# Normalising the rows sent to the experts on ScalarE instead of GpSimd, with the semaphore counts and the schedule adjusted

A Trainium2 kernel in raw Bass, reviewed for correctness before it was run.

## The reference

~~~python
import numpy as np
import jax
import jax.numpy as jnp
def _softmax(x, axis=-1):
    return jax.nn.softmax(x, axis=axis)
def _gelu(x):
    return jax.nn.gelu(x, approximate=True)
def _silu(x):
    return jax.nn.silu(x)
def _sigmoid(x):
    return jax.nn.sigmoid(x)
def _layernorm(x, axis=-1, eps=1e-05):
    m = jnp.mean(x, axis=axis, keepdims=True)
    v = jnp.var(x, axis=axis, keepdims=True)
    return (x - m) / jnp.sqrt(v + eps)
def _scatter_add(tgt, idx, src, axis=0):
    return tgt.at[idx].add(src)
def _segment_sum(src, seg, n):
    return jax.ops.segment_sum(src, seg, n)
kernel_name = 'mk_seq_postln_d1_jaxref_r8_889007'
def setup_inputs(seed: int=0):
    np.random.seed(seed)
    _w = jnp.asarray
    def _L0_attn_setup():
        import jax, jax.numpy as jnp
        import numpy as np
        D_MODEL = 128
        N_HEADS = 16
        LAMBDA = 0.5
        EPS = 1e-09
        key = jax.random.key(seed)
        ks = jax.random.split(key, 5)
        B, L, D = (2, 256, D_MODEL)
        scale = 1.0 / np.sqrt(D)
        return {'x': jax.random.normal(ks[0], (B, L, D), dtype=jnp.float32), 'Wq': jax.random.normal(ks[1], (D, D), dtype=jnp.float32) * scale, 'bq': jnp.zeros((D,), dtype=jnp.float32), 'Wk': jax.random.normal(ks[2], (D, D), dtype=jnp.float32) * scale, 'bk': jnp.zeros((D,), dtype=jnp.float32), 'Wv': jax.random.normal(ks[3], (D, D), dtype=jnp.float32) * scale, 'bv': jnp.zeros((D,), dtype=jnp.float32), 'Wo': jax.random.normal(ks[4], (D, D), dtype=jnp.float32) * scale, 'bo': jnp.zeros((D,), dtype=jnp.float32)}
    _L0_attn_in = _L0_attn_setup()
    def _L0_ffn_setup():
        import jax, jax.numpy as jnp
        import numpy as np
        JITTER_EPS = 0.01
        def phi_routing(logits, jitter_eps=JITTER_EPS):
            m, sel = jax.lax.top_k(logits, 2)
            T, E = logits.shape
            m1 = m[:, :1]
            factor1 = jnp.maximum(jnp.abs(logits), m1)
            mask1 = (m1 - logits) / factor1 > 2.0 * jitter_eps
            p1 = jax.nn.softmax(jnp.where(mask1, -jnp.inf, logits), axis=-1)
            mult1 = jnp.take_along_axis(p1, sel[:, :1], axis=-1)
            m2 = m[:, 1:2]
            factor2 = jnp.maximum(jnp.abs(logits), m2)
            mask2 = (m2 - logits) / factor2 > 2.0 * jitter_eps
            drop_top1 = jnp.arange(E)[None, :] == sel[:, :1]
            p2 = jax.nn.softmax(jnp.where(mask2 | drop_top1, -jnp.inf, logits), axis=-1)
            mult2 = jnp.take_along_axis(p2, sel[:, 1:2], axis=-1)
            return (jnp.concatenate([mult1, mult2], axis=-1), sel)
        key = jax.random.key(seed)
        k = jax.random.split(key, 5)
        B, S, H, F, E = (1, 64, 128, 512, 8)
        return {'hidden_states': jax.random.normal(k[0], (B, S, H), jnp.float32), 'gate_w': jax.random.normal(k[1], (E, H), jnp.float32) * 0.02, 'w1': jax.random.normal(k[2], (E, F, H), jnp.float32) * 0.02, 'w2': jax.random.normal(k[3], (E, H, F), jnp.float32) * 0.02, 'w3': jax.random.normal(k[4], (E, F, H), jnp.float32) * 0.02}
    _L0_ffn_in = _L0_ffn_setup()
    _d = {'L0_attn_x': _L0_attn_in['x'], 'L0_attn_Wq': _L0_attn_in['Wq'], 'L0_attn_bq': _L0_attn_in['bq'], 'L0_attn_Wk': _L0_attn_in['Wk'], 'L0_attn_bk': _L0_attn_in['bk'], 'L0_attn_Wv': _L0_attn_in['Wv'], 'L0_attn_bv': _L0_attn_in['bv'], 'L0_attn_Wo': _L0_attn_in['Wo'], 'L0_attn_bo': _L0_attn_in['bo'], 'L0_ffn_gate_w': _L0_ffn_in['gate_w'], 'L0_ffn_w1': _L0_ffn_in['w1'], 'L0_ffn_w2': _L0_ffn_in['w2'], 'L0_ffn_w3': _L0_ffn_in['w3']}
    _x0 = _d['L0_attn_x']
    _d['L0_attn_x'] = jax.random.normal(jax.random.fold_in(jax.random.key(seed), 1), (16, 512, 128), dtype=_x0.dtype)
    del _x0
    return _d
def reference(L0_attn_x, L0_attn_Wq, L0_attn_bq, L0_attn_Wk, L0_attn_bk, L0_attn_Wv, L0_attn_bv, L0_attn_Wo, L0_attn_bo, L0_ffn_gate_w, L0_ffn_w1, L0_ffn_w2, L0_ffn_w3):
    def _L0_attn_ref(x, Wq, bq, Wk, bk, Wv, bv, Wo, bo):
        import jax, jax.numpy as jnp
        import numpy as np
        D_MODEL = 128
        N_HEADS = 16
        LAMBDA = 0.5
        EPS = 1e-09
        B, L, D = x.shape
        H = N_HEADS
        dk = D // H
        def heads(y):
            return y.reshape(B, L, H, dk).transpose(0, 2, 1, 3)
        Q = heads(x @ Wq.T + bq)
        K = heads(x @ Wk.T + bk)
        V = heads(x @ Wv.T + bv)
        scores = jnp.einsum('bhqd,bhkd->bhqk', Q, K) / jnp.sqrt(jnp.float32(dk))
        probs = jax.nn.softmax(scores, axis=-1)
        intervened = probs.at[:, :, :, 0].set(0.0)
        denom = jnp.clip(intervened.sum(axis=-1, keepdims=True), 1e-09, None)
        intervened = intervened / denom
        combined = probs + LAMBDA * (intervened - probs)
        attn_out = jnp.einsum('bhqk,bhkd->bhqd', combined, V)
        attn_out = attn_out.transpose(0, 2, 1, 3).reshape(B, L, D)
        return attn_out @ Wo.T + bo
    def _L0_ffn_ref(hidden_states, gate_w, w1, w2, w3):
        import jax, jax.numpy as jnp
        import numpy as np
        JITTER_EPS = 0.01
        def phi_routing(logits, jitter_eps=JITTER_EPS):
            m, sel = jax.lax.top_k(logits, 2)
            T, E = logits.shape
            m1 = m[:, :1]
            factor1 = jnp.maximum(jnp.abs(logits), m1)
            mask1 = (m1 - logits) / factor1 > 2.0 * jitter_eps
            p1 = jax.nn.softmax(jnp.where(mask1, -jnp.inf, logits), axis=-1)
            mult1 = jnp.take_along_axis(p1, sel[:, :1], axis=-1)
            m2 = m[:, 1:2]
            factor2 = jnp.maximum(jnp.abs(logits), m2)
            mask2 = (m2 - logits) / factor2 > 2.0 * jitter_eps
            drop_top1 = jnp.arange(E)[None, :] == sel[:, :1]
            p2 = jax.nn.softmax(jnp.where(mask2 | drop_top1, -jnp.inf, logits), axis=-1)
            mult2 = jnp.take_along_axis(p2, sel[:, 1:2], axis=-1)
            return (jnp.concatenate([mult1, mult2], axis=-1), sel)
        B, S, H = hidden_states.shape
        E = w1.shape[0]
        x = hidden_states.reshape(-1, H)
        logits = x @ gate_w.T
        routing_weights, selected = phi_routing(logits)
        T = x.shape[0]
        wte = jnp.zeros((T, E), x.dtype).at[jnp.arange(T)[:, None], selected].add(routing_weights)
        out = jnp.zeros_like(x)
        for e in range(E):
            h = jax.nn.silu(x @ w1[e].T) * (x @ w3[e].T)
            out = out + wte[:, e:e + 1] * (h @ w2[e].T)
        return out.reshape(B, S, H)
    x = L0_attn_x
    x = _layernorm(x + _L0_attn_ref(x, L0_attn_Wq, L0_attn_bq, L0_attn_Wk, L0_attn_bk, L0_attn_Wv, L0_attn_bv, L0_attn_Wo, L0_attn_bo), axis=-1)
    x = _layernorm(x + _L0_ffn_ref(x, L0_ffn_gate_w, L0_ffn_w1, L0_ffn_w2, L0_ffn_w3), axis=-1)
    return x
_drawn_inputs = setup_inputs
def setup_inputs(seed=0):
    import zlib
    import numpy as np
    out = dict(_drawn_inputs(seed))
    spreads = {'L0_attn_bq': (0.0, 0.756),
     'L0_attn_bk': (0.0, 0.8),
     'L0_attn_bv': (0.0, 0.1),
     'L0_attn_bo': (0.0, 0.1)}
    factors = {'L0_ffn_gate_w': 3.968, 'L0_ffn_w1': 3.481, 'L0_ffn_w2': 3.463, 'L0_ffn_w3': 3.464}
    for name, (base, spread) in spreads.items():
        noise = np.random.default_rng([zlib.crc32(name.encode()), seed]).standard_normal(out[name].shape)
        drawn = base * np.exp(spread * noise) if base else spread * noise
        out[name] = jnp.asarray(drawn.astype(out[name].dtype))
    for name, factor in factors.items():
        out[name] = (out[name] * factor).astype(out[name].dtype)
    return out
~~~

## The kernel before

This version passed the check below.

Parts that the change does not touch are left out, as marked.

~~~python
from contextlib import ExitStack
import numpy as np
import concourse.bass as bass
from concourse import mybir
P = 128
NB, L, D = 16, 512, 128
NH = 16
DK = D // NH
NT = NB * L
QC = L // P
HG = 4
NG = NH // HG
VW = 32
PARTS = 3
KR = PARTS * PARTS * DK
KPLANES = 2 * PARTS
MB = 3
MR = 2
E, F = 8, 512
FC = F // P
HALVES = 2
TK = HALVES * P
REGION = NT + TK
FULL = 2 * NT // TK - (E - 1)
TILES = FULL + (2 * NT - FULL * TK) // P + E - 1
ROUTED = NB - 3
FIRST = 2 * ROUTED * L // TK - (E - 1)
ROW = 132
SKIP = 1 << 20
IDLE = 24
EPS = 1e-5
JITTER2 = 0.02
SCALE = float(1.0 / np.sqrt(np.float32(DK)))
BIG = 3.0e38
def layer(nc, xT, x, wqT, wkT, wvT, woT, bq, bk, bv, bo, gateT, w1T, w3T, w2T, out):
    f32, bf16, i32 = mybir.dt.float32, mybir.dt.bfloat16, mybir.dt.int32
    ALU, ACT, AXX = mybir.AluOpType, mybir.ActivationFunctionType, mybir.AxisListType.X
    q_parts_d = nc.dram_tensor("q_parts_d", [2, PARTS, DK, NH * L], bf16).ap()
    k_parts_d = nc.dram_tensor("k_parts_d", [2, KPLANES, DK, NH * L], bf16).ap()
    y_d = nc.dram_tensor("y_d", [2 * NT, D], f32).ap()
    rows_d = nc.dram_tensor("rows_d", [E * REGION + E * TK, ROW], f32).ap()
# ... lines 42 to 45 left out
    with ctx:
        def sb(name, shape, dt=f32):
            return ctx.enter_context(nc.sbuf_tensor(name + "_sb", shape, dt))
        def sem(name):
            return ctx.enter_context(nc.semaphore(name))
        regions = [sb(f"region{n}", [P, E * F]) for n in range(4)]
        QS = [regions[n][:, :].bitcast(bf16).rearrange("p (h q) -> p h q", h=NH) for n in (0, 1)]
        KS = [regions[n][:, :].bitcast(bf16).rearrange("p (h q) -> p h q", h=NH) for n in (2, 3)]
        W1, W3, W2 = regions[0], regions[2], regions[1]
        pt_flat = [sb(f"probs{n}", [P, HG * QC * L]) for n in range(2)]
        PT = [t[:, :].rearrange("p (j c q) -> p j c q", j=HG, c=QC) for t in pt_flat]
# ... lines 57 to 71 left out
        QM, KM = ([t[:, n, :] for n in range(MB)] for t in maxima_sb)
        full = [sb(f"full_{n}", [P, L]) for n in "qk"]
        qk_parts = [sb(f"{n}_parts", [P, PARTS, L], bf16) for n in "qk"]
        VE = [sb(f"values{n}", [P, QC, NH, VW]) for n in range(2)]
        notkey0 = sb("notkey0", [P, 1])
        warm = sb("warm", [P, 1])
        rowmax = [sb(f"rowmax{n}", [P, HG * QC]) for n in range(2)]
        negmax = [sb(f"negmax{n}", [HG * QC, P]) for n in range(2)]
        negmax_parts = [sb(f"negmax_parts{n}", [HG * QC, MR, P], bf16) for n in range(2)]
        TN = sb("TN", [P, NG, L // VW, VW])
        recips = sb("recips", [P, 2, NG * QC * HG])
        T1, T2 = (sb(n, [P, NG, L // VW, DK]) for n in ("T1", "T2"))
        attn = sb("attn", [P, L // VW, NG, DK])
        attnT = sb("attnT", [D, L])
        attn_out = sb("attn_out", [P, QC, D + E])
        ysum = sb("ysum", [P, QC, D])
        stats = sb("stats", [P, QC, 6])
        meanvar = sb("meanvar", [P, QC, 2])
        minushalf, rstd = (sb(n, [P, QC]) for n in ("minushalf", "rstd"))
        LL = sb("logits", [P, 2, QC, E])
        rev = sb("rev", [P, QC, E])
        eoff = sb("eoff", [P, E])
        top = sb("top", [P, 2, QC])
        mags = sb("magnitudes", [P, QC, E])
        rank = sb("rank", [P, QC])
        H = sb("H", [P, 2, QC, E])
        Hs = sb("Hs", [P, QC, E])
        place = sb("place", [P, QC, E])
        dist = sb("dist", [P, 2, QC, E])
        absl = sb("absl", [P, QC, E])
        factor = sb("factor", [P, 2, QC, E])
        kept = sb("kept", [P, 2, QC, E])
        expd = sb("expd", [P, 2, QC, E])
        wsum = sb("wsum", [P, 2, QC])
# ... lines 106 to 109 left out
        XE = [sb(f"sent{n}", [P, QC, 2, ROW]) for n in range(2)]
        padrow = sb("padrow", [P, ROW])
        f_meanvar = sb("final_meanvar", [P, 2, QC, 2])
        f_vareps, f_negmean, f_rstd, f_shift = (sb(f"final_{n}", [P, 2, QC])
                                                for n in ("vareps", "negmean", "rstd", "shift"))
        f_stats = sb("final_stats", [P, 2, QC, 6])
        partition = sb("partition", [P, 1])
# ... lines 117 to 119 left out
        def table(words):
            first = table_at[0]
            table_at[0] += words
            return table_words[:, first:table_at[0]]
        expert, row0, woff, tile_step = (table(TILES) for n in range(4))
        cnt, tiles, cum, taken, move, upto, start = (table(E) for n in range(7))
# ... lines 126 to 128 left out
        def psum(name, banks):
            return ctx.enter_context(nc.psum_tensor(name, [P, banks, L], f32))
# ... lines 131 to 135 left out
        RING, YRING = 6, 3
        values_flat = VE[0][:, :, :, :].rearrange("p c h v -> p (c h v)")
        XG = [values_flat[:, n * HALVES * ROW:(n + 1) * HALVES * ROW].rearrange("p (w r) -> p w r", w=HALVES)
              for n in range(RING)]
        parts_flat = [t[:, :, :].rearrange("p t q -> p (t q)").bitcast(f32) for t in qk_parts]
        XGT = [parts_flat[1][:, n * TK:(n + 1) * TK] for n in range(2)]
        XB = [QM[0].bitcast(f32), QM[1].bitcast(f32),
              values_flat[:, RING * HALVES * ROW:RING * HALVES * ROW + TK], parts_flat[1][:, 2 * TK:3 * TK]]
        BRING = len(XB)
        at = 0
        SG = [carve(0, at + n * FC * TK, FC * TK).rearrange("p (c q) -> p c q", c=FC) for n in range(2)]
        at += 2 * FC * TK
        HH = [carve(0, at + n * FC * TK, FC * TK).rearrange("p (c q) -> p c q", c=FC) for n in range(2)]
        at += 2 * FC * TK
        YO = [carve(0, at + n * TK, TK).rearrange("p (w d) -> p w d", w=HALVES) for n in range(YRING)]
        W1T, W3T = ([t[:, :] for t in ts] for ts in (xT_sb, full))
        up_ps, lin_ps = (mx_ps[:, 2 * n:2 * n + 2, :].rearrange("p k (c q) -> p (k c) q", q=TK) for n in range(2))
        xgt_ps, y_ps = ring_ps[0][:, 0, :], ring_ps[1][:, 0, :]
        def tile_by_expert(first, last):
            words = (last - first) * E
            return [parts_flat[0][0:1, n * words:(n + 1) * words].rearrange("p (t e) -> p t e", e=E) for n in range(2)]
        FRING, RRING = 6, 4
# ... lines 158 to 160 left out
        RES = [carve3(2 * FRING + n) for n in range(RRING)]
# ... lines 162 to 201 left out
        UNITS, STEPS = NB * NG, 2 * QC
        PERIODS = range(-3 * NG, NB * NG)
        def is_unit(u):
            return 0 <= u < UNITS
        def is_seq(b):
            return 0 <= b < NB
        BEHIND = {(1, 1): ("px", -2), (1, 3): ("v0", 1), (1, 5): ("v1", 1), (2, 5): ("wo0", -1), (2, 7): ("wo1", -1),
                  (3, 1): ("q", 3), (3, 5): ("k", 3)}
        ONCE = {(-2 * NG, 0): ("gc", 0), (-2 * NG + 1, 0): ("gw", 0)}
        ROUTE = {(0, 0): 0, (0, 2): 1, (0, 4): 2, (1, 4): 3, (2, 0): 4, (2, 4): 5}
# ... lines 212 to 229 left out
        TAIL_RING = {(1, 1): ("px", NB - 2), (4, 0): ("wo0", NB - 1), (4, 1): ("wo1", NB - 1),
                     (15, 1): ("px", NB - 1)}
        TAIL = ring_count
# ... lines 233 to 275 left out
        SPARE, SENT = 16, 16 * 2 * QC
        NORM, LN, RT, SENT_STEPS, OFFS = 6, 2 * QC, 20, QC + 3, QC + 1
        block = ctx.enter_context(nc.Block())
        @block.sync
        def _(sp):
# ... lines 281 to 377 left out
            load_x(NB - 1)
            sp.wait_ge(s_scattered, SPARE + SENT * ROUTED)
            sp.wait_ge(s_tab_done, 1)
            sp.wait_ge(s_pv_ready, UNITS - NG)
# ... lines 382 to 400 left out
            for t in range(TILES):
# ... lines 402 to 405 left out
                elif t == FIRST:
                    sp.wait_ge(s_scattered, SPARE + SENT * NB)
                    sp.wait_ge(s_pad, 16 * E)
                    sp.wait_ge(s_tab_done, 3)
# ... lines 410 to 435 left out
        def _(pe):
            def ring_bank(*what):
                n = ring_at[what]
                if n >= 3:
                    pe.wait_ge(s_ring_done, n - 2 if n < TAIL else n)
                return bank_of(n)
            def maxima(u, c):
# ... lines 443 to 614 left out
        def _(act):
            for dst, src in ((bq_sb, bq), (bk_sb, bk)):
                nc.scalar.dma_start(dst[:, :], src).then_inc(s_biases_qk, 16)
            act.wait_ge(s_pool_const, 1)
            nc.scalar.activation(warm[:, :], ones[:, 0:1], ACT.Identity).then_inc(s_warm, 1)
            act.wait_ge(s_biases_qk, 16 * 2)
            def ring_bank(*what):
                act.wait_ge(s_ring_ready, ring_at[what] + 1)
                return bank_of(ring_at[what])
            def exp_chunk(u, i):
                if i == 0 and u >= 2:
                    act.wait_ge(s_pv_ready, u - 1)
                nc.scalar.activation(PT[u % 2][:, i // QC, i % QC, :], ring_bank("st", u, i),
                                     ACT.Exp, scale=SCALE).then_inc(s_ring_done, 1)
            def negmax_rows(u):
                if u >= 2:
                    act.wait_ge(s_m_split, u - 1)
                nc.scalar.activation(negmax[u % 2][:, :], ring_bank("mT", u)[0:HG * QC, 0:P], ACT.Copy)\
                  .then_inc(s_ring_done, 1)
            def behind(name, b):
                if name == "gc":
                    act.wait_ge(s_weights, s_weights_last)
                    nc.scalar.activation(wog_sb[:, 0:D], wo_sb[:, :], ACT.Copy, scale=0.5).then_inc(s_woh, 1)
                bank = ring_bank(name, b)
                if name in ("q", "k"):
                    which = int(name == "k")
                    if b > 0:
                        act.wait_ge(*split_done(b - 1, which))
                    done = nc.scalar.activation(full[which][:, :], bank, ACT.Identity, bias=(bq_sb, bk_sb)[which][:, 0:1])
                elif name == "gc":
                    nc.scalar.activation(wvg_sb[:, D:D + E], bank[:, 0:E], ACT.Copy)
                    done = nc.scalar.activation(ysum[:, 0:2, :], bank[:, P:3 * P].rearrange("p (n d) -> p n d", n=2), ACT.Copy)
                elif name == "gw":
                    nc.scalar.activation(wog_sb[:, D:D + E], bank[:, 0:E], ACT.Copy)
                    done = nc.scalar.activation(bog_sb[:, :], bank[:, E:2 * E], ACT.Copy)
                elif name in ("v0", "v1"):
                    chunks = slice(QC // 2 * int(name[1:]), QC // 2 * (int(name[1:]) + 1))
                    if b == 0:
                        act.wait_ge(s_const_dve, 10)
                    if b >= 2:
                        act.wait_ge(s_pv_ready, NG * (b - 1))
                    if b >= 3:
                        act.wait_ge(s_pre, 2 * (b - 2))
                    rows = bank[:, 0:QC // 2 * (D + E)].rearrange("p (c d) -> p c d", c=QC // 2)
                    nc.scalar.activation(xgate[b % 3][:, chunks, :], rows[:, :, D:D + E], ACT.Copy)
                    done = nc.scalar.activation(VE[b % 2][:, chunks, :, DK:2 * DK],
                                                rows[:, :, 0:D].rearrange("p c (h d) -> p c h d", h=NH), ACT.Copy)
                elif name in ("wo0", "wo1"):
                    chunks = slice(QC // 2 * int(name[2:]), QC // 2 * (int(name[2:]) + 1))
                    if b > 0:
                        act.wait_ge(s_ysum, b)
                        act.wait_ge(s_pre, 2 * b)
                    done = nc.scalar.activation(attn_out[:, chunks, :], bank[:, 0:QC // 2 * (D + E)]
                                                .rearrange("p (c d) -> p c d", c=QC // 2), ACT.Copy)
# ... lines 669 to 672 left out
            def load_first_queries(u):
                act.wait_ge(*stored(0, 0))
                act.wait_ge(s_ones, 1)
                if u < MB:
                    for j in range(HG):
                        nc.scalar.dma_start(maxima_rows(QM, u, j), maxima_queries(u, j)).then_inc(maxima_in(u)[0], 16)
                nc.scalar.dma_start(score_rows(QS[0], u), score_queries(0, u)).then_inc(qk_loaded(u)[0], 16)
            def magnitudes(b):
                act.wait_ge(s_logits, b + 1)
                if b > 0:
                    act.wait_ge(s_rt, RT * b)
                nc.scalar.activation(mags[:, :, :], LL[:, 0, :, :], ACT.Abs).then_inc(s_mags, 1)
            def routing_exp(b):
                act.wait_ge(s_rt, RT * b + 8)
                nc.scalar.activation(expd[:, :, :, :], dist[:, :, :, :], ACT.Exp, scale=-1.0).then_inc(s_expd, 1)
            for p in PERIODS:
                b, g = divmod(p, NG)
                for k in range(STEPS):
                    if is_unit(p):
                        exp_chunk(p, 2 * k)
                        exp_chunk(p, 2 * k + 1)
                    if k == 1 and is_unit(p + 1):
                        negmax_rows(p + 1)
                    if (p, k) in ONCE:
                        behind(*ONCE[p, k])
                        if ONCE[p, k] == ("gw", 0):
                            for u in (0, 1):
                                load_first_queries(u)
                    if (g, k) in BEHIND:
                        name, off = BEHIND[g, k]
                        if is_seq(b + off):
                            behind(name, b + off)
                            if (name, b + off) == ("v1", 0):
                                for u in (2, 3):
                                    load_first_queries(u)
                    if (g, k) == (0, 2) and is_seq(b - 2):
                        magnitudes(b - 2)
                    if (g, k) == (0, 6) and is_seq(b - 2):
                        routing_exp(b - 2)
            def copy_weights(t):
                if t >= 2:
                    act.wait_ge(s_lin, t - 1)
                if t == FIRST:
                    act.wait_ge(s_tab_done, 3)
                expert = act.value_load(woff_i[0:1, t:t + 1], min_val=0, max_val=(E - 1) * F)
                for to, held in ((W1T, W1), (W3T, W3)):
                    nc.scalar.activation(to[t % 2], held[:, bass.ds(expert, F)], ACT.Copy, scale=2.0)\
                      .then_inc(s_w_copied, 1)
            def small_tile_in(t):
                act.wait_ge(s_xgt_ready, t - FULL + 1)
                n = P * halves(t)
                nc.scalar.activation(XGT[t % 2][:, 0:n], xgt_ps[:, TK * (t % 2):TK * (t % 2) + n], ACT.Copy)\
                  .then_inc(s_xgt, 1)
            act.wait_ge(s_tab_done, 1)
            act.wait_ge(s_w13, 16 * 2 * NG)
            act.wait_ge(*split_done(NB - 1, 1))
            copy_weights(0)
            for t in range(TILES):
                if is_tile(t + 1):
                    copy_weights(t + 1)
                act.wait_ge(s_up, t + 1)
                if t == 0:
                    act.wait_ge(s_pv_ready, UNITS - 1)
                n = P * halves(t)
                nc.scalar.activation(SG[t % 2][:, :, 0:n], up_ps[:, :, 0:n], ACT.Silu).then_inc(s_silu, 1)
                if FULL <= t + 1 < TILES:
                    small_tile_in(t + 1)
                if t in (0, 10):
                    magnitudes(NB - 2 if t == 0 else NB - 1)
                if t in (1, 13):
                    routing_exp(NB - 2 if t == 1 else NB - 1)
                for place in range(2):
                    if (t, place) in TAIL_RING:
                        behind(*TAIL_RING[t, place])
            for b in range(NB):
                act.wait_ge(s_f_rstd, 3 * (b + 1))
                if b >= RRING:
                    act.wait_ge(s_f_stored[b % RRING], 16 * (b // RRING))
                for c in range(QC):
                    last = nc.scalar.activation(RES[b % RRING][:, c, :], sum_ps[b % 4][:, P * c:P * (c + 1)], ACT.Identity,
                                                scale=f_rstd[:, b % 2, c:c + 1], bias=f_shift[:, b % 2, c:c + 1])
                last.then_inc(s_f_norm, 1)
        @block.vector
        def _(dve):
            V = nc.vector
# ... lines 758 to 764 left out
            def clear(n):
# ... lines 766 to 768 left out
                cst(V.tensor_scalar(VE[n][:, 0, :, 2 * DK + 1], VE[n][:, 0, :, 2 * DK + 1], notkey0[:, 0:1],
                                    None, ALU.mult))
                cst(V.memset(XE[n][:, :, :, :], 0.0))
            dve.wait_ge(s_const, 1)
            clear(0)
# ... lines 774 to 776 left out
            dve.wait_ge(s_k0_step, 1)
            V.tensor_tensor(exact[:, :], exact[:, :], parts[:, 0, :], ALU.subtract).then_inc(s_k0_step, 1)
            dve.wait_ge(s_k0_step, 2)
            V.tensor_copy(parts[:, 1, :], exact[:, :]).then_inc(s_k0_step, 1)
            dve.wait_ge(s_k0_step, 3)
            V.tensor_tensor(parts[:, 2, :], exact[:, :], parts[:, 1, :], ALU.subtract).then_inc(s_k0_split, 1)
            V.memset(regions[3][64:P, :], two_ones).then_inc(s_ones, 1)
            clear(1)
            def maxima(u, c):
                n = QC * u + c
                if c == 0 and u >= 2:
                    dve.wait_ge(s_ring_ready, ring_at["mT", u - 2] + 1)
                dve.wait_ge(s_mx_ready, n + 1)
                V.tensor_reduce(rowmax[u % 2][:, :].rearrange("p (j c) -> p j c", c=QC)[:, :, c], mx_ps[:, :, :], axis=AXX,
                                op=ALU.max, negate=True).then_inc(s_mx_done, 1)
            def sums_by_query(u):
                b, g = divmod(u, NG)
                if g == 0 and b > 0:
                    dve.wait_ge(s_norm, NORM * (b - 1) + 5)
                dve.wait_ge(s_pv_ready, u + 1)
                V.transpose(TN[:, g, :, :].rearrange("p c v -> p (c v)"), acc_ps[:, 0, :]).then_inc(s_acc_drained, 1)
            SUMS = TN[:, :, :, :].rearrange("p g c v -> p (g c) v")
            z, z2 = SUMS[:, :, 2 * DK], SUMS[:, :, 2 * DK + 1]
            r1, r2 = recips[:, 0, :], recips[:, 1, :]
            def reciprocals(b, which):
                if which == 0:
                    dve.wait_ge(s_acc_drained, NG * (b + 1))
                    V.scalar_tensor_tensor(out=r2, in0=z, scalar=1e-9, in1=z2, op0=ALU.mult, op1=ALU.max)\
                     .then_inc(s_norm, 1)
                    V.reciprocal(r1, z).then_inc(s_norm, 1)
                else:
                    dve.wait_ge(s_norm, NORM * b + 1)
                    V.reciprocal(r2, r2).then_inc(s_norm, 1)
            def attn_to_rows(b):
                dve.wait_ge(s_norm, NORM * (b + 1))
                if b > 0:
                    dve.wait_ge(s_ring_ready, ring_at["wo1", b - 1] + 1)
                V.transpose(attnT[:, :], attn[:, :, :, :].rearrange("p c g d -> p (c g d)")).then_inc(s_at, 1)
            def ln_stats(b):
                dve.wait_ge(s_ysum, b + 1)
                for c in range(QC):
                    V.bn_stats(stats[:, c, :], ysum[:, c, :]).then_inc(s_ln, 1)
            def ln_moments(b):
                if b > 0:
                    dve.wait_ge(s_sent_step, SENT_STEPS * (b - 1) + QC)
                for c in range(QC):
                    dve.wait_ge(s_ln, LN * b + c + QC)
                    V.bn_aggr(meanvar[:, c, :], stats[:, c, :]).then_inc(s_ln, 1)
            H1, H2 = H[:, 0, :, :], H[:, 1, :, :]
            L1, L2 = LL[:, 0, :, :], LL[:, 1, :, :]
            def per_chunk(x):
                return x.unsqueeze(2).to_broadcast([P, QC, E])
            def per_choice(x):
                return x.unsqueeze(1).to_broadcast([P, 2, QC, E])
            def route(rb, part):
                par = rb % 2
                def rt(n):
                    dve.wait_ge(s_rt, RT * rb + n)
                def best(s, step):
                    V.tensor_reduce(top[:, s, :], LL[:, s, :, :], axis=AXX, op=ALU.max).then_inc(s_rt, 1)
                    rt(step + 1)
                    V.scalar_tensor_tensor(out=dist[:, s, :, :], in0=LL[:, s, :, :], scalar=-1.0,
                                           in1=per_chunk(top[:, s, :]), op0=ALU.mult, op1=ALU.add).then_inc(s_rt, 1)
                def first_of_best(s, step):
                    rt(step)
                    V.scalar_tensor_tensor(out=absl[:, :, :], in0=dist[:, s, :, :], scalar=0.0, in1=rev[:, :, :],
                                           op0=ALU.is_equal, op1=ALU.mult).then_inc(s_rt, 1)
                    rt(step + 1)
                    V.tensor_reduce(rank[:, :], absl[:, :, :], axis=AXX, op=ALU.max).then_inc(s_rt, 1)
# ... lines 846 to 849 left out
                elif part == 1:
# ... lines 851 to 853 left out
                    V.scalar_tensor_tensor(out=L2, in0=H1, scalar=-BIG, in1=L1,
                                           op0=ALU.mult, op1=ALU.add).then_inc(s_rt, 1)
                    rt(6)
                    best(1, 6)
# ... lines 858 to 863 left out
                elif part == 3:
# ... lines 865 to 868 left out
                    V.scalar_tensor_tensor(out=kept[:, :, :, :], in0=factor[:, :, :, :], scalar=JITTER2,
                                           in1=dist[:, :, :, :], op0=ALU.mult, op1=ALU.is_ge).then_inc(s_rt, 1)
                elif part == 4:
                    rt(14)
                    dve.wait_ge(s_expd, rb + 1)
                    V.tensor_tensor(factor[:, :, :, :], kept[:, :, :, :], expd[:, :, :, :], ALU.mult)\
                     .then_inc(s_rt, 1)
                    rt(15)
                    V.tensor_reduce(wsum[:, :, :], factor[:, :, :, :], axis=AXX, op=ALU.add).then_inc(s_rt, 1)
                    rt(16)
                    if is_seq(rb - 2):
                        dve.wait_ge(s_scattered, SPARE + SENT * (rb - 1))
                    V.reciprocal(XE[par][:, :, :, D + 1].rearrange("p c s -> p s c"), wsum[:, :, :])\
                     .then_inc(s_rt, 1)
                else:
                    dve.wait_ge(s_offs, OFFS * (rb + 1))
                    V.tensor_tensor(place[:, :, :], prefix[:, 0, :, :], offs[:, 0:QC, :], ALU.add).then_inc(s_rt, 1)
                    rt(18)
                    V.tensor_tensor(factor[:, :, :, :], H[:, :, :, :], per_choice(place[:, :, :]), ALU.mult)\
                     .then_inc(s_rt, 1)
                    rt(19)
# ... lines 890 to 895 left out
            def whole_tiles(n, rows):
                tb(V.tensor_copy(tabi[:, :], n))
                tb(V.tensor_scalar(tabi[:, :], tabi[:, :], rows.bit_length() - 1, None, ALU.logical_shift_right))
                tb(V.tensor_copy(tiles, tabi[:, :]))
            def running_sum():
                of, into = padded[:, 0, :], padded[:, 1, :]
                tb(V.tensor_copy(of[:, E:2 * E], tiles))
                for shift in (1, 2):
                    tb(V.tensor_tensor(into[:, E:2 * E], of[:, E:2 * E], of[:, E - shift:2 * E - shift], ALU.add))
                    of, into = into, of
                tb(V.tensor_tensor(cum, of[:, E:2 * E], of[:, E - 4:2 * E - 4], ALU.add))
            def tile_places(first, last):
                ge, gn = tile_by_expert(first, last)
                which = slice(first, last)
# ... lines 910 to 919 left out
                tb(V.tensor_reduce(no, gn, axis=AXX, op=ALU.add))
            def tile_rows(first, last, rows):
                which = slice(first, last)
                no = tile_step[:, 0:last - first]
# ... lines 924 to 1072 left out
        def _(pool):
            G = nc.gpsimd
# ... lines 1075 to 1084 left out
            cst(G.tensor_scalar(centre[:, :], ident[:, :], -1.0 / D, 2.0, ALU.add, ALU.mult))
            cst(G.memset(minushalf[:, :], -0.5))
            cst(G.iota(rev[:, :, :], pattern=[[0, QC], [-1, E]], base=E, channel_multiplier=0,
                       allow_small_or_imprecise_dtypes=True))
            cst(G.iota(eoff[:, :], pattern=[[REGION // 64, E]], base=0, channel_multiplier=0,
                       allow_small_or_imprecise_dtypes=True))
            cst(G.tensor_scalar(eoff[:, :], eoff[:, :], 64.0, None, ALU.mult))
            cst(G.iota(partition[:, :], pattern=[[0, 1]], base=0, channel_multiplier=1,
                       allow_small_or_imprecise_dtypes=True))
            cst(G.tensor_scalar(notkey0[:, :], partition[:, :], 0.0, None, ALU.is_gt))
            cst(G.iota(dest[:, :, :], pattern=[[NT, 2], [P, QC]], base=0, channel_multiplier=1,
                       allow_small_or_imprecise_dtypes=True))
# ... lines 1097 to 1101 left out
            def split_negmax(u):
# ... lines 1103 to 1107 left out
                G.tensor_tensor(negmax_parts[u % 2][:, 1, :], negmax[u % 2][:, :], negmax_parts[u % 2][:, 0, :],
                                ALU.subtract).then_inc(s_m_split, 1)
            def split_qk(b, which):
                n = split_no(b, which)
# ... lines 1112 to 1116 left out
                pool.wait_ge(s_split_step, 3 * n + 1)
                G.tensor_tensor(exact[:, :], exact[:, :], parts[:, 0, :], ALU.subtract).then_inc(s_split_step, 1)
                pool.wait_ge(s_split_step, 3 * n + 2)
                G.tensor_copy(parts[:, 1, :], exact[:, :]).then_inc(s_split_step, 1)
                pool.wait_ge(s_split_step, 3 * n + 3)
                G.tensor_tensor(parts[:, 2, :], exact[:, :], parts[:, 1, :], ALU.subtract).then_inc(s_split, 1)
            def values_without_key0(b):
                VEb = VE[b % 2]
# ... lines 1125 to 1130 left out
                pool.wait_ge(s_v_step, 3 * b + 1)
                G.tensor_scalar(VEb[:, 0, :, DK:2 * DK], VEb[:, 0, :, 0:DK], notkey0[:, 0:1], None,
                                ALU.mult).then_inc(s_v_step, 1)
                G.tensor_copy(VEb[:, 1:QC, :, DK:2 * DK], VEb[:, 1:QC, :, 0:DK]).then_inc(s_v_step, 1)
            def normalise(b):
                SUMS = TN[:, :, :, :].rearrange("p g c v -> p (g c) v")
# ... lines 1137 to 1140 left out
                pool.wait_ge(s_norm, NORM * b + 3)
                G.tensor_tensor(by_head(T1), SUMS[:, :, 0:DK], per_head(0), ALU.mult).then_inc(s_norm, 1)
                G.tensor_tensor(by_head(T2), SUMS[:, :, DK:2 * DK], per_head(1), ALU.mult).then_inc(s_norm, 1)
                pool.wait_ge(s_norm, NORM * b + 5)
                if b > 0:
# ... lines 1146 to 1151 left out
                    pool.wait_ge(s_weights, s_weights_last)
                G.tensor_tensor(x_sb[:, :, :], x_sb[:, :, :],
                                bo_sb[:, :].unsqueeze(1).to_broadcast([P, QC, D]), ALU.add).then_inc(s_xb, 1)
            def residual(b):
                pool.wait_ge(s_ring_done, ring_at["wo1", b] + 1)
                if b > 0:
                    pool.wait_ge(s_logits, b)
                G.tensor_tensor(pregate[:, :, :], attn_out[:, :, D:D + E], xgate[b % 3][:, :, :], ALU.add)\
                 .then_inc(s_pre, 1)
                pool.wait_ge(s_xb, b + 1)
                if b > 0:
                    pool.wait_ge(s_sent_step, SENT_STEPS * b)
                G.tensor_tensor(ysum[:, :, :], attn_out[:, :, 0:D], x_sb[:, :, :], ALU.add).then_inc(s_ysum, 1)
            def inverse_deviation(b):
                pool.wait_ge(s_ln, LN * (b + 1))
                G.tensor_scalar(rstd[:, :], meanvar[:, :, 1], EPS, 4.0, ALU.add, ALU.mult).then_inc(s_rstd, 1)
                pool.wait_ge(s_rstd, 2 * b + 1)
                pool.wait_ge(s_pre, 2 * b + 1)
                G.tensor_tensor(pregate[:, :, :], pregate[:, :, :],
                                bog_sb[:, :].unsqueeze(1).to_broadcast([P, QC, E]), ALU.add).then_inc(s_pre, 1)
                G.tensor_tensor(rstd[:, :], rstd[:, :], minushalf[:, :], ALU.pow).then_inc(s_rstd, 1)
                pool.wait_ge(s_rstd, 2 * b + 2)
                pool.wait_ge(s_pre, 2 * b + 2)
                if b > 0:
                    pool.wait_ge(s_rt, RT * b)
                    pool.wait_ge(s_mags, b)
                G.tensor_tensor(LL[:, 0, :, :], pregate[:, :, :],
                                rstd[:, :].unsqueeze(2).to_broadcast([P, QC, E]), ALU.mult).then_inc(s_logits, 1)
            def send_x(b):
                pool.wait_ge(s_rstd, 2 * (b + 1))
                if b >= 2:
                    pool.wait_ge(s_scattered, SPARE + SENT * (b - 1))
                first, second = XE[b % 2][:, :, 0, 0:D], XE[b % 2][:, :, 1, 0:D]
                for c in range(QC):
                    G.tensor_scalar(first[:, c, :], ysum[:, c, :], meanvar[:, c, 0:1], rstd[:, c:c + 1],
                                    ALU.subtract, ALU.mult).then_inc(s_sent_step, 1)
                pool.wait_ge(s_sent_step, SENT_STEPS * b + QC)
                G.tensor_copy(second, first).then_inc(s_sent_step, 1)
                G.tensor_copy(XE[b % 2][:, :, :, D].bitcast(i32).rearrange("p c s -> p s c"), dest[:, :, :])\
                 .then_inc(s_sent_step, 1)
                pool.wait_ge(s_sent_step, SENT_STEPS * b + QC + 2)
                G.tensor_scalar(dest[:, :, :], dest[:, :, :], float(L), None, ALU.add).then_inc(s_sent_step, 1)
            def count_rows(b):
                pool.wait_ge(s_ring_done, ring_at["px", b] + 1)
                if b > 0:
                    pool.wait_ge(s_rt, RT * (b - 1) + 18)
                if b == ROUTED + 1:
                    pool.wait_ge(s_tab_done, 1)
                if b > 0:
                    pool.wait_ge(s_offs, OFFS * b)
                G.tensor_copy(offs[:, 0, :], offs[:, QC, :] if b > 0 else eoff[:, :]).then_inc(s_offs, 1)
                for c in range(QC):
                    pool.wait_ge(s_offs, OFFS * b + 1 + c)
                    G.tensor_tensor(offs[:, c + 1, :], offs[:, c, :], prefix[:, 1, c, :], ALU.add).then_inc(s_offs, 1)
            def scatter(b, s, chunks=range(QC)):
                pool.wait_ge(s_rt, RT * (b + 1))
                pool.wait_ge(s_sent_step, SENT_STEPS * (b + 1))
                for c in chunks:
                    G.indirect_dma_start(rows_d, bass.IndirectOffsetOnAxis(ap=pos[b % 2][:, s, c:c + 1], axis=0),
                                         XE[b % 2][:, c, s, :], None).then_inc(s_scattered, 16)
            r = E * REGION
            G.dma_start(rows_d[r:r + E * TK, :].rearrange("(e p) w -> p e w", p=P),
                        padrow[:, :].unsqueeze(1).to_broadcast([P, E * HALVES, ROW])).then_inc(s_scattered, 16)
            for p in PERIODS:
                b, g = divmod(p, NG)
                if is_unit(p + 1):
                    split_negmax(p + 1)
                if g == 3 and is_seq(b - 1):
                    inverse_deviation(b - 1)
                if g == 0:
                    if is_seq(b - 3):
                        scatter(b - 3, 0)
                    if is_seq(b - 2):
                        pool.wait_ge(s_rt, RT * (b - 2) + 12)
                    if is_seq(b - 1):
                        add_bo(b - 1)
                    if is_seq(b + 2):
                        split_qk(b + 2, 0)
                if g == 1:
                    if is_seq(b - 1):
                        normalise(b - 1)
                    if is_seq(b - 2):
                        count_rows(b - 2)
                    if is_seq(b + 2) and b + 2 > 0:
                        split_qk(b + 2, 1)
                if g == 2:
                    if is_seq(b - 3):
                        scatter(b - 3, 1)
                    if is_seq(b - 1):
                        residual(b - 1)
                    if is_seq(b + 1):
                        values_without_key0(b + 1)
                if g == 3:
                    if is_seq(b - 1):
                        send_x(b - 1)
                    if b == NB - 1:
                        for s in range(2):
                            scatter(b - 2, s)
            def chunk(n):
                return n // QC, range(n % QC, n % QC + 1)
            def tail(t):
                b = NB - 1
                if t == 0:
                    add_bo(b)
                elif t == 1:
                    normalise(b)
                elif t == 2:
                    count_rows(b - 1)
                elif t == 5:
                    residual(b)
                elif t == 7:
                    inverse_deviation(b)
                elif t == 17:
                    send_x(b)
                elif t == 18:
                    count_rows(b)
                elif 20 <= t < 20 + 2 * QC:
                    scatter(b, *chunk(t - 20))
                if 6 <= t < 6 + 2 * QC:
                    scatter(b - 1, *chunk(t - 6))
            for t in range(TILES):
                tail(t)
                pool.wait_ge(s_y, t + 1)
                for w in range(halves(t)):
                    G.indirect_dma_start(y_d, bass.IndirectOffsetOnAxis(
                        ap=XG[t % RING][:, w, D:D + 1].bitcast(i32), axis=0), YO[t % YRING][:, w, :], None,
                        bounds_check=2 * NT - 1, oob_is_err=False).then_inc(s_y_out[t % YRING], 16)
            for b in range(NB):
                n = b % 2
                pool.wait_ge(s_f_step, 2 * QC * (b + 1))
                if b >= 2:
                    pool.wait_ge(s_f_norm, b - 1)
                G.tensor_scalar(f_negmean[:, n, :], f_meanvar[:, n, :, 0], -1.0, None, ALU.mult).then_inc(s_f_rstd, 1)
                pool.wait_ge(s_f_vareps, b + 1)
                G.tensor_tensor(f_rstd[:, n, :], f_vareps[:, n, :], minushalf[:, :], ALU.pow).then_inc(s_f_rstd, 1)
                pool.wait_ge(s_f_rstd, 3 * b + 2)
                G.tensor_tensor(f_shift[:, n, :], f_negmean[:, n, :], f_rstd[:, n, :], ALU.mult).then_inc(s_f_rstd, 1)
_SHAPES = {
    "xT": (D, NT), "x": (NT, D), "wqT": (D, D), "wkT": (D, D), "wvT": (D, D), "woT": (D, D),
# ... lines 1291 to 1293 left out
def kernel(**inputs):
# ... lines 1295 to 1313 left out
    args = [nc.dram_tensor(k, list(_SHAPES[k]), mybir.dt.float32, kind="ExternalInput").ap() for k in _SHAPES]
    out = nc.dram_tensor("out", [NT, D], mybir.dt.float32, kind="ExternalOutput").ap()
# ... lines 1316 to 1319 left out
~~~

## The change

The first layer norm's output rows, which are scattered to the expert regions, were computed on GpSimd in four `tensor_scalar` calls per sequence. The change moves that work to ScalarE as `ACT.Identity` with a per-partition scale `rstd` and bias `shift` = -mean·rstd, spread over the odd steps of a later period. GpSimd now computes only the small `shift` tile. It then finishes the rows (second copy, destination index) in `finish_sent`, one period later than before, which takes load off GpSimd.

~~~diff
--- before.py
+++ after.py
@@ -86,9 +86,9 @@
         attn_out = sb("attn_out", [P, QC, D + E])
         ysum = sb("ysum", [P, QC, D])
         stats = sb("stats", [P, QC, 6])
         meanvar = sb("meanvar", [P, QC, 2])
-        minushalf, rstd = (sb(n, [P, QC]) for n in ("minushalf", "rstd"))
+        minushalf, rstd, shift = (sb(n, [P, QC]) for n in ("minushalf", "rstd", "shift"))
         LL = sb("logits", [P, 2, QC, E])
         rev = sb("rev", [P, QC, E])
         eoff = sb("eoff", [P, E])
         top = sb("top", [P, 2, QC])
@@ -684,8 +684,15 @@
                 nc.scalar.activation(mags[:, :, :], LL[:, 0, :, :], ACT.Abs).then_inc(s_mags, 1)
             def routing_exp(b):
                 act.wait_ge(s_rt, RT * b + 8)
                 nc.scalar.activation(expd[:, :, :, :], dist[:, :, :, :], ACT.Exp, scale=-1.0).then_inc(s_expd, 1)
+            def normed_rows(b, c):
+                if c == 0:
+                    act.wait_ge(s_rstd, 4 * (b + 1))
+                    if b >= 2:
+                        act.wait_ge(s_scattered, SPARE + SENT * (b - 1))
+                nc.scalar.activation(XE[b % 2][:, c, 0, 0:D], ysum[:, c, :], ACT.Identity, scale=rstd[:, c:c + 1],
+                                     bias=shift[:, c:c + 1]).then_inc(s_sent_step, 1)
             for p in PERIODS:
                 b, g = divmod(p, NG)
                 for k in range(STEPS):
                     if is_unit(p):
@@ -704,8 +711,10 @@
                             behind(name, b + off)
                             if (name, b + off) == ("v1", 0):
                                 for u in (2, 3):
                                     load_first_queries(u)
+                    if g == 0 and k % 2 == 1 and is_seq(b - 2):
+                        normed_rows(b - 2, k // 2)
                     if (g, k) == (0, 2) and is_seq(b - 2):
                         magnitudes(b - 2)
                     if (g, k) == (0, 6) and is_seq(b - 2):
                         routing_exp(b - 2)
@@ -738,8 +747,11 @@
                 if FULL <= t + 1 < TILES:
                     small_tile_in(t + 1)
                 if t in (0, 10):
                     magnitudes(NB - 2 if t == 0 else NB - 1)
+                if t in (2, 16):
+                    for c in range(QC):
+                        normed_rows(NB - 2 if t == 2 else NB - 1, c)
                 if t in (1, 13):
                     routing_exp(NB - 2 if t == 1 else NB - 1)
                 for place in range(2):
                     if (t, place) in TAIL_RING:
@@ -817,9 +829,9 @@
                 for c in range(QC):
                     V.bn_stats(stats[:, c, :], ysum[:, c, :]).then_inc(s_ln, 1)
             def ln_moments(b):
                 if b > 0:
-                    dve.wait_ge(s_sent_step, SENT_STEPS * (b - 1) + QC)
+                    dve.wait_ge(s_rstd, 4 * b)
                 for c in range(QC):
                     dve.wait_ge(s_ln, LN * b + c + QC)
                     V.bn_aggr(meanvar[:, c, :], stats[:, c, :]).then_inc(s_ln, 1)
             H1, H2 = H[:, 0, :, :], H[:, 1, :, :]
@@ -1163,29 +1175,28 @@
                     pool.wait_ge(s_sent_step, SENT_STEPS * b)
                 G.tensor_tensor(ysum[:, :, :], attn_out[:, :, 0:D], x_sb[:, :, :], ALU.add).then_inc(s_ysum, 1)
             def inverse_deviation(b):
                 pool.wait_ge(s_ln, LN * (b + 1))
+                if b > 0:
+                    pool.wait_ge(s_sent_step, SENT_STEPS * (b - 1) + QC)
                 G.tensor_scalar(rstd[:, :], meanvar[:, :, 1], EPS, 4.0, ALU.add, ALU.mult).then_inc(s_rstd, 1)
-                pool.wait_ge(s_rstd, 2 * b + 1)
+                pool.wait_ge(s_rstd, 4 * b + 1)
                 pool.wait_ge(s_pre, 2 * b + 1)
                 G.tensor_tensor(pregate[:, :, :], pregate[:, :, :],
                                 bog_sb[:, :].unsqueeze(1).to_broadcast([P, QC, E]), ALU.add).then_inc(s_pre, 1)
                 G.tensor_tensor(rstd[:, :], rstd[:, :], minushalf[:, :], ALU.pow).then_inc(s_rstd, 1)
-                pool.wait_ge(s_rstd, 2 * b + 2)
+                pool.wait_ge(s_rstd, 4 * b + 2)
                 pool.wait_ge(s_pre, 2 * b + 2)
                 if b > 0:
                     pool.wait_ge(s_rt, RT * b)
                     pool.wait_ge(s_mags, b)
                 G.tensor_tensor(LL[:, 0, :, :], pregate[:, :, :],
                                 rstd[:, :].unsqueeze(2).to_broadcast([P, QC, E]), ALU.mult).then_inc(s_logits, 1)
-            def send_x(b):
-                pool.wait_ge(s_rstd, 2 * (b + 1))
-                if b >= 2:
-                    pool.wait_ge(s_scattered, SPARE + SENT * (b - 1))
+                G.tensor_tensor(shift[:, :], meanvar[:, :, 0], rstd[:, :], ALU.mult).then_inc(s_rstd, 1)
+                pool.wait_ge(s_rstd, 4 * b + 3)
+                G.tensor_scalar(shift[:, :], shift[:, :], -1.0, None, ALU.mult).then_inc(s_rstd, 1)
+            def finish_sent(b):
                 first, second = XE[b % 2][:, :, 0, 0:D], XE[b % 2][:, :, 1, 0:D]
-                for c in range(QC):
-                    G.tensor_scalar(first[:, c, :], ysum[:, c, :], meanvar[:, c, 0:1], rstd[:, c:c + 1],
-                                    ALU.subtract, ALU.mult).then_inc(s_sent_step, 1)
                 pool.wait_ge(s_sent_step, SENT_STEPS * b + QC)
                 G.tensor_copy(second, first).then_inc(s_sent_step, 1)
                 G.tensor_copy(XE[b % 2][:, :, :, D].bitcast(i32).rearrange("p c s -> p s c"), dest[:, :, :])\
                  .then_inc(s_sent_step, 1)
@@ -1224,8 +1235,10 @@
                     if is_seq(b - 2):
                         pool.wait_ge(s_rt, RT * (b - 2) + 12)
                     if is_seq(b - 1):
                         add_bo(b - 1)
+                    if is_seq(b - 2):
+                        finish_sent(b - 2)
                     if is_seq(b + 2):
                         split_qk(b + 2, 0)
                 if g == 1:
                     if is_seq(b - 1):
@@ -1241,10 +1254,8 @@
                         residual(b - 1)
                     if is_seq(b + 1):
                         values_without_key0(b + 1)
                 if g == 3:
-                    if is_seq(b - 1):
-                        send_x(b - 1)
                     if b == NB - 1:
                         for s in range(2):
                             scatter(b - 2, s)
             def chunk(n):
@@ -1256,14 +1267,16 @@
                 elif t == 1:
                     normalise(b)
                 elif t == 2:
                     count_rows(b - 1)
+                elif t == 4:
+                    finish_sent(b - 1)
                 elif t == 5:
                     residual(b)
                 elif t == 7:
                     inverse_deviation(b)
                 elif t == 17:
-                    send_x(b)
+                    finish_sent(b)
                 elif t == 18:
                     count_rows(b)
                 elif 20 <= t < 20 + 2 * QC:
                     scatter(b, *chunk(t - 20))
~~~

## The check

The check is the build for the chip, then a run in the instruction-level simulator with its race detector on. The run must end, and the outputs must be finite and agree with the reference within bounds. The ways it can end:

A. it passes
B. a data race: two accesses to the same memory (SBUF, PSUM or DRAM) that nothing orders, a PSUM bank conflict among them
C. a semaphore race: a wait that different increments can meet, or an increment or clear that is not ordered with a wait and can change what the wait sees
D. deadlock or hang: instructions wait on each other for ever, whether the build finds the cycle, the simulator stops, or the run times out
E. NaN or inf turns up in an output or on the way
F. wrong values: finite, but they differ from the reference by more than the check allows
G. a read of memory that was never written or still holds another tile's data, or an access out of bounds
H. the build refuses the kernel: no space, an operand or instruction that the hardware rules do not allow, or a check of the builder such as low-precision accumulation
I. the chip stops the program with an error

## The review, before the run

**Counts on `s_rstd`.** Each sequence now adds four: add/mult, pow, shift product, negation. GpSimd waits `4 * b + 1`, `4 * b + 2` and `4 * b + 3`, so each step sees its predecessor. ScalarE waits `4 * (b + 1)` and `ln_moments` waits `4 * b`. The latter covers the last reader of `meanvar`, the shift product, now that the rows no longer read it. Every visible wait was rescaled.

**Counts on `s_sent_step`.** There are still seven per sequence, now four from ScalarE and three from GpSimd. Two engines on this semaphore need an order, since it is waited for at partial counts.
- `finish_sent(b)` waits `7b+4` before its three increments.
- `normed_rows(b+1)` waits for `inverse_deviation(b+1)`. In GpSimd's stream that follows `residual(b+1)`, which waits `SENT_STEPS * (b + 1)`.
- So ScalarE's next four cannot stand in for GpSimd's three. In the tail, `finish_sent(14)` at t=4, `residual(15)` at t=5 and `inverse_deviation(15)` at t=7 keep that order.

**Buffers.**
- `ysum`: `residual(b)` rewrites it only after `7b`, so after ScalarE's reads. ScalarE reads it after the chain `s_ysum`, `s_ln`, `s_rstd`.
- `rstd`, `shift`: rewritten after `SENT_STEPS * (b - 1) + QC`, when all four activations have finished.
- `XE` at start: the DVE memset is covered by ScalarE's earlier `act.wait_ge(s_const_dve, 10)`, assuming the elided `clear` lines bring the total to ten.
- `XE` reuse: ScalarE waits `SPARE + SENT * (b - 1)`. `finish_sent` inherits this through `s_sent_step`.
- DVE's write of column `D + 1` touches different bytes from the new writes.

**Deadlock.** `normed_rows(b-2)` runs at period (b,0), k=1,3,5,7. Its inputs come from GpSimd at (b-1,3) and from scatters issued by (b-1,2).

GpSimd at (b,0) now stalls until ScalarE's k=7, which delays `split_qk(b+2, 0)`. It already waited there for `RT * (b - 2) + 12`. Its next period also opens with `split_negmax`, which needs ScalarE at (b,1), k=1. Visible consumers of that split come later, at (b,3). The SP stream is elided, so a store placed ahead of an urgent load remains a small risk.

In the tail, GpSimd at t=4 waits on ScalarE at t=2, and at t=17 on t=16. ScalarE's inputs there (`s_rstd` 60 and 64, scatters of sequences 12 and 13) are already issued. Sequences 0 to 13 run in the main loop and 14 and 15 in the tail, each once.

**Least trusted: `s_scattered`.** Previously GpSimd itself waited `SPARE + SENT * (b - 1)` in `send_x(b)` before issuing `scatter(b-1, 0)`. Now that scatter is issued at (b+2,0) ahead of `finish_sent(b)`, while ScalarE waits for the same count.

For b=5 the threshold is 16+128·4=528, and up to 592 increments may be issued. Four DMAs of sequence 4 could in principle stand in for late ones of sequence 3. The Trainium skill's DMA page warns against sharing one semaphore among DMAs in flight.

The version that passed already did this in its tail. `scatter(14)` went out at t=6 to 13 with no wait for sequence 13, then `send_x(15)` waited `SPARE + SENT * 14`. DVE's route of sequence 15 waits for the same count. These DMAs share GpSimd's queue, so the check evidently accepts their issue order. The older scatters were also issued two periods earlier.

**Numerics and build.** `ysum·rstd - mean·rstd` equals the old expression up to rounding. The Trainium skill's ScalarE page gives scale and bias as one fused multiply-add, and the final norm already uses this operand form. Routing logits use the unchanged path. `shift` adds 16 bytes per partition of data, and the loop variable `shift` in `running_sum` is local to that function.

Chances: A 0.80, B 0.03, C 0.08, D 0.05, E 0.005, F 0.015, G 0.01, H 0.01, I 0.00.

Forecast: A

## The result

The version failed with a semaphore race.

~~~text
SemaphoreRace: Pool (I-22227) increments semaphore 153:scattered from 144 to 160 and is not ordered after Activation (I-15007)'s wait for it >= 144, which can be met by Pool (I-21866) (incremented it to 16), Pool (I-22109) (incremented it to 32), Pool (I-22112) (incremented it to 48), Pool (I-22115) (incremented it to 64), Pool (I-22118) (incremented it to 80), Pool (I-22177) (incremented it to 96), Pool (I-22180) (incremented it to 112), Pool (I-22183) (incremented it to 128), Pool (I-22186) (incremented it to 144) and also by Pool (I-22109) (incremented it to 32), Pool (I-22112) (incremented it to 48), Pool (I-22115) (incremented it to 64), Pool (I-22118) (incremented it to 80), Pool (I-22177) (incremented it to 96), Pool (I-22180) (incremented it to 112), Pool (I-22183) (incremented it to 128), Pool (I-22186) (incremented it to 144) and this update: on hardware the wait may pass after either.
~~~

## The repair

A later version passed the same check. Against the failing version:

~~~diff
--- before.py
+++ after.py
@@ -682,20 +682,18 @@
                 if b > 0:
                     act.wait_ge(s_rt, RT * b)
                 nc.scalar.activation(mags[:, :, :], LL[:, 0, :, :], ACT.Abs).then_inc(s_mags, 1)
             def routing_exp(b):
                 act.wait_ge(s_rt, RT * b + 8)
                 nc.scalar.activation(expd[:, :, :, :], dist[:, :, :, :], ACT.Exp, scale=-1.0).then_inc(s_expd, 1)
             def normed_rows(b, c):
                 if c == 0:
                     act.wait_ge(s_rstd, 4 * (b + 1))
-                    if b >= 2:
-                        act.wait_ge(s_scattered, SPARE + SENT * (b - 1))
                 nc.scalar.activation(XE[b % 2][:, c, 0, 0:D], ysum[:, c, :], ACT.Identity, scale=rstd[:, c:c + 1],
                                      bias=shift[:, c:c + 1]).then_inc(s_sent_step, 1)
             for p in PERIODS:
                 b, g = divmod(p, NG)
                 for k in range(STEPS):
                     if is_unit(p):
                         exp_chunk(p, 2 * k)
                         exp_chunk(p, 2 * k + 1)
                     if k == 1 and is_unit(p + 1):
@@ -1172,18 +1170,20 @@
                  .then_inc(s_pre, 1)
                 pool.wait_ge(s_xb, b + 1)
                 if b > 0:
                     pool.wait_ge(s_sent_step, SENT_STEPS * b)
                 G.tensor_tensor(ysum[:, :, :], attn_out[:, :, 0:D], x_sb[:, :, :], ALU.add).then_inc(s_ysum, 1)
             def inverse_deviation(b):
                 pool.wait_ge(s_ln, LN * (b + 1))
                 if b > 0:
                     pool.wait_ge(s_sent_step, SENT_STEPS * (b - 1) + QC)
+                if b >= 2:
+                    pool.wait_ge(s_scattered, SPARE + SENT * (b - 1))
                 G.tensor_scalar(rstd[:, :], meanvar[:, :, 1], EPS, 4.0, ALU.add, ALU.mult).then_inc(s_rstd, 1)
                 pool.wait_ge(s_rstd, 4 * b + 1)
                 pool.wait_ge(s_pre, 2 * b + 1)
                 G.tensor_tensor(pregate[:, :, :], pregate[:, :, :],
                                 bog_sb[:, :].unsqueeze(1).to_broadcast([P, QC, E]), ALU.add).then_inc(s_pre, 1)
                 G.tensor_tensor(rstd[:, :], rstd[:, :], minushalf[:, :], ALU.pow).then_inc(s_rstd, 1)
                 pool.wait_ge(s_rstd, 4 * b + 2)
                 pool.wait_ge(s_pre, 2 * b + 2)
                 if b > 0:
~~~

## Which parts matter

Each of these was run through the same check:

- only the part of the repair at lines 691 to 692 (from `if b >= 2:`) of the failing version: failed with a data race ("RaceCondition: Single-core race (core 0) / WRITE(sent0_sb) without proper synchronization with prior op READ(sent0_sb) that updates scattered to 32, but this WRITE only waited on scattered >= 0. The prior op is SDMA packets on SWDGE queue 0 (qPoolDynamic) engines 0,1,2,3,4,5,6,7,8,9,10,11,12,13,14,15 (#1 on engine 0). / Prior Instruction I-22095 :  PL DMACopy out=[dt.float32@rows_d_set:[[132, 69632], [1, 132]]] in=[dt.float32@sent0_sb_set:[[1056, 128], [1, 132]], dt.int32@pos0_sb_set:[[8, 128], [1, 1]], R[Pool_last_index_22093]] queue=qPoolDynamic mode=C")
- only the part of the repair at lines 1181 to 1181 (from `G.tensor_scalar(rstd[:, :], meanvar[:, :, 1], EPS, 4.0, ALU.add, ALU.m`) of the failing version: passed the check

## Why

The race is on the wait that moved to ScalarE in `normed_rows`: `act.wait_ge(s_scattered, SPARE + SENT * (b - 1))`. `SPARE` is 16 and `SENT` is 16·2·4 = 128. The line first runs for b = 2, where the threshold is 144, the value in the message.

The increments can be counted out. The pad DMA takes `s_scattered` to 16 (I-21866). `scatter(0, 0)` issues four DMAs and takes it to 80 (I-22109 to I-22118). `scatter(0, 1)` takes it to 144 (I-22177 to I-22186). The next increment, 144 to 160, is the first chunk of `scatter(1, 0)`, so that is I-22227.

In the failing version `scatter(1, 0)` runs on GpSimd at period (4,0), where `b - 3` is 1. `normed_rows(2, 0)` runs on ScalarE in the same period at k = 1. The scatter's own waits are for `RT * (b + 1)` = 40 and `SENT_STEPS * (b + 1)` = 14. Both concern sequences 0 and 1, and neither depends on ScalarE having passed its wait. `finish_sent(2)`, which does depend on it, comes after the scatter in GpSimd's stream.

So up to thirteen increments of 16 may be outstanding when nine meet the wait. The message gives both sets: the nine intended, or the eight scatters of sequence 0 plus I-22227 without the pad DMA.

Before the change, the wait stood in `send_x(2)` on GpSimd at (3,3). By then `scatter(0, 0)` at (3,0) and `scatter(0, 1)` at (3,2) had been issued and nothing more: exactly 144. Program order put `scatter(1, 0)` behind the wait. The same wait also served to keep later increments away, and that was lost in the move.

The repair adds to `inverse_deviation(b)`, on GpSimd, `if b >= 2:` and `pool.wait_ge(s_scattered, SPARE + SENT * (b - 1))`. For b = 2 this is at (3,3) again. For b up to 14 the count issued there equals the threshold; at b = 14 both are 16 + 128·13 = 1680. ScalarE inherits the order through `act.wait_ge(s_rstd, 4 * (b + 1))`. This is a real order, not a silenced check.

The runs of parts decide the rest. The added wait alone passed, with ScalarE's wait still in place. Removing ScalarE's two lines alone failed with a data race on `sent0_sb`. The scatter that takes the count to 32, first chunk of `scatter(0, 0)`, reads rows that nothing then keeps from being overwritten. The removal is therefore not part of the cure; it drops a wait that the new one makes redundant.

Two things stay open. For b = 15 the repaired wait stands at t = 7, after the first chunk of `scatter(14)` at t = 6, so 1824 is issued against a threshold of 1808. The check accepts this and no run shows why. Nor is it shown whether the checker would also let a late scatter of sequence 0, rather than the pad, be the one missing.

## On a chip

Yes in principle: the Trainium skill's page "DMA: Bandwidth & Descriptors" says that engines finish independently and that increments of a later DMA on a shared semaphore can fill the count for an earlier one, so ScalarE could overwrite rows of `XE` that a late scatter still reads. The one combination that the message names leaves out only the pad DMA and would not by itself harm `XE`. No chip run is shown, and the older scatters are issued two or more periods earlier, so harm may be rare.

## The review in hindsight

The review found the place, named it as least trusted, and stated the lost order: "Previously GpSimd itself waited `SPARE + SENT * (b - 1)` in `send_x(b)` before issuing `scatter(b-1, 0)`." It then chose A and gave C 0.08.

The step that went wrong is "The version that passed already did this in its tail", followed by "so the check evidently accepts their issue order". It assumed without checking that one accepted case covers the new one. In the tail, `scatter(14)` stands before `send_x(15)`'s wait in GpSimd's own program order. In the new code the scatter and the wait are on two engines with no order either way. The review also cited DVE's wait for sequence 15, but its place in the tail is in lines left out, so that case could not be compared from the page. It also set aside the warning about shared DMA semaphores that it had just cited.

Its example was b = 5. The first trip, b = 2, shows the same excess in the numbers of the message. At (3,3) exactly 144 is issued. At (4,0) the first chunk of `scatter(1, 0)` raises it to 160, behind waits of 40 and 14 that know nothing of ScalarE's wait. The remark that the older scatters were issued two periods earlier concerns timing and orders nothing.

## What to carry to other kernels

When a semaphore wait moves to another engine, list what the old wait held back in its own stream, above all later increments of the same semaphore. Work out, for the first trip that waits and for each trip placed differently, how much has been issued when the wait is reached; if a further increment is ordered neither after the wait nor after the earlier ones, the count can be met by the wrong set. Keep such a wait on the engine that issues the increments, ahead of the next increment in its stream, and pass the order on through another semaphore, as the repair does with `s_rstd`. One accepted instance elsewhere in a kernel does not show that a differently ordered one is accepted.
